# A change to a kernel

A Trainium2 kernel in Tile for eight cores. Each change is traced through the code before it is run; then its result is given, and at the end why.

## The inputs

From the reference program:

~~~python
kernel_name = 'mk_prb_d2_jaxref_r8_de883c'
~~~

The reference program's inputs, by name, type and shape, before any split over the cores:

~~~text
L0_attn_x: bfloat16 [32, 256, 128]
L0_attn_Wq: bfloat16 [128, 128]
L0_attn_bq: bfloat16 [128]
L0_attn_Wk: bfloat16 [128, 128]
L0_attn_bk: bfloat16 [128]
L0_attn_Wv: bfloat16 [128, 128]
L0_attn_bv: bfloat16 [128]
L0_attn_Wo: bfloat16 [128, 128]
L0_attn_bo: bfloat16 [128]
L0_ffn_gate_w: bfloat16 [8, 128]
L0_ffn_gate_b: bfloat16 [8]
L0_ffn_w1: bfloat16 [8, 512, 128]
L0_ffn_b1: bfloat16 [8, 512]
L0_ffn_w2: bfloat16 [8, 128, 512]
L0_ffn_b2: bfloat16 [8, 128]
L1_attn_W_qkv: bfloat16 [128, 384]
L1_attn_b_qkv: bfloat16 [384]
L1_attn_ln_w: bfloat16 [128]
L1_attn_ln_b: bfloat16 [128]
L1_ffn_shared_w1: bfloat16 [512, 128]
L1_ffn_shared_w2: bfloat16 [128, 512]
L1_ffn_experts_w1: bfloat16 [8, 512, 128]
L1_ffn_experts_w2: bfloat16 [8, 128, 512]
L1_ffn_gate_w: bfloat16 [8, 128]
~~~

## The kernel

This version passes the check below. Parts that the changes do not touch are left out, as marked.

~~~python
import contextlib
import numpy as np
import concourse.bass as bass
from concourse import mybir
BF = mybir.dt.bfloat16
HF = mybir.dt.float16
F32 = mybir.dt.float32
ALU = mybir.AluOpType
ACT = mybir.ActivationFunctionType
AX = mybir.AxisListType
RG = [list(range(8))]
ALL = ("core_a", "core_b", "hbm")
CAP = 64
def input_shard_spec():
    return {
        "L0_attn_x": (None, ALL, None),
        "L0_ffn_w1": (ALL, None, None),
        "L0_ffn_w2": (ALL, None, None),
        "L1_ffn_experts_w1": (ALL, None, None),
        "L1_ffn_experts_w2": (ALL, None, None),
    }
def _consts():
# ... lines 23 to 27 left out
    upper = p[:, None] < p[None]
    iota = np.broadcast_to(np.arange(1, CAP + 1)[None], (128, CAP))
    heads = (p[:, None] // 8 == np.arange(16)[None])
    ch = np.concatenate([ident, upper, iota, heads], axis=1).astype(np.float16)
    k, q = p[:, None], p[None]
    same = (k // 32 == q // 32)
# ... lines 34 to 37 left out
def kernel(tc, ins, outs):
    nc = tc.nc
    V, S, G, T, D = nc.vector, nc.scalar, nc.gpsimd, nc.tensor, nc.sync
    full = lambda t: t[tuple(slice(None) for _ in t.shape)]
    ins = {k: full(v) for k, v in ins.items()}
# ... lines 43 to 49 left out
    with st:
        sb = st.enter_context(tc.sbuf_pool(name="sb", bufs=1))
        wk = st.enter_context(tc.sbuf_pool(name="wk", bufs=2))
        ps = st.enter_context(tc.psum_pool(name="ps", bufs=2))
        dr = st.enter_context(tc.tile_pool(name="dr", bufs=1, space=bass.MemoryType.DRAM))
        def pst(shape, dt=F32, tag="mm"):
            return ps.tile(shape, dt, name="pt", tag=tag, bufs={"mm": 3, "sc": 2, "d": 1}[tag])
        epst = sb.tile([128, 1], F32, name="epst")
        V.memset(epst[:], 1e-5)
        warm = sb.tile([128, 1], F32, name="warm")
        S.activation(out=warm[:], in_=epst[:], func=ACT.Sqrt, bias=epst[:])
        x_sb = sb.tile([128, 8, 128], BF, name="x_sb")
# ... lines 62 to 64 left out
        ch = sb.tile([128, 272 + CAP], HF, name="ch")
        D.dma_start(out=ch[:], in_=ch_d[:, :])
        cf = sb.tile([128, 13], F32, name="cf")
        S.dma_start(out=cf[:], in_=cf_d[:, :])
        wnat = sb.tile([128, 4, 128], BF, name="wnat", tag="wnat")
        for i, n in ((1, "Wk"), (2, "Wv"), (0, "Wq"), (3, "Wo")):
            D.dma_start(out=wnat[:, i, :], in_=ins["L0_attn_" + n])
        bqk = sb.tile([128, 4], BF, name="bqk")
        D.dma_start(out=bqk[:, 1:2], in_=ins["L0_attn_bk"].unsqueeze(1))
        D.dma_start(out=bqk[:, 0:1], in_=ins["L0_attn_bq"].unsqueeze(1))
        rows = sb.tile([128, 5, 128], BF, name="rows")
        def bcast(q, dst, src):
            q.dma_start(out=dst, in_=src.unsqueeze(0).broadcast_to([128, src.shape[0]]))
        bcast(D, rows[:, 0, :], ins["L0_attn_bv"])
        wl = sb.tile([128, 24, 128], BF, name="wl", tag="wl")
        S.dma_start(out=wl[:, 0:4, :], in_=ins["L0_ffn_w1"].rearrange("e (n p) d -> p (e n) d", p=128))
        S.dma_start(out=wl[:, 4:8, :], in_=ins["L0_ffn_w2"].rearrange("e d (n p) -> d (e n) p", p=128))
        gnat = sb.tile([16, 128], BF, name="gnat")
        D.dma_start(out=gnat[0:8, :], in_=ins["L0_ffn_gate_w"])
        D.dma_start(out=gnat[8:16, :], in_=ins["L1_ffn_gate_w"])
        gb = sb.tile([128, 8], BF, name="gb")
        bcast(D, gb[:], ins["L0_ffn_gate_b"])
        b1n = sb.tile([32, 128], BF, name="b1n")
        D.dma_start(out=b1n[:], in_=ins["L0_ffn_b1"].rearrange("e (n p) -> (e n) p", p=128))
        b2p = sb.tile([128, 1024], BF, name="b2p")
        bcast(D, b2p[:], ins["L0_ffn_b2"].flatten())
        bcast(D, rows[:, 1, :], ins["L0_attn_bo"])
        bcast(D, rows[:, 2, :], ins["L1_attn_b_qkv"][256:384])
        bcast(D, rows[:, 3, :], ins["L1_attn_ln_w"])
        bcast(D, rows[:, 4, :], ins["L1_attn_ln_b"])
        D.dma_start(out=wl[:, 8:12, :], in_=ins["L1_ffn_experts_w1"].rearrange("e (n p) d -> p (e n) d", p=128))
        D.dma_start(out=wl[:, 12:16, :], in_=ins["L1_ffn_experts_w2"].rearrange("e d (n p) -> d (e n) p", p=128))
        D.dma_start(out=wl[:, 16:20, :], in_=ins["L1_ffn_shared_w1"].rearrange("(n p) d -> p n d", p=128))
        D.dma_start(out=wl[:, 20:24, :], in_=ins["L1_ffn_shared_w2"].rearrange("d (n p) -> d n p", p=128))
        pid = D.partition_id()
        wqkv = sb.tile([128, 384], BF, name="wqkv")
        D.dma_start(out=wqkv[:], in_=ins["L1_attn_W_qkv"])
        D.dma_start(out=bqk[:, 2:4], in_=ins["L1_attn_b_qkv"][0:256].rearrange("(n p) -> p n", p=128), allow_slow_non_contiguous=True)
        masks = sb.tile([128, 2, 128], F32, name="masks")
        D.dma_start(out=masks[:, 0, :], in_=own_d[:, :])
        D.dma_start(out=masks[:, 1, :], in_=halo_d[bass.ds(pid, 1), :, :].flatten_outer_dims())
        idh = ch[:, 0:128]
        upp = ch[:, 128:256]
        iot = ch[:, 256:256 + CAP]
        m8 = cf[:, 0:8]
        m4 = cf[:, 8:12]
        sl1 = cf[:, 12:13]
        idb = sb.tile([128, 128], BF, name="idb")
        V.tensor_copy(out=idb[:], in_=idh)
        hdb = sb.tile([128, 16], BF, name="hdb")
        V.tensor_copy(out=hdb[:], in_=ch[:, 256 + CAP:272 + CAP])
        oneh = sb.tile([128, 128], HF, name="oneh")
        G.memset(oneh[:], 1.0)
        class Norm:
            def __init__(self, src):
                self.src = src
                self.xn = sb.tile([128, 8, 128], HF, name="xn", tag="xn")
                self.xT = sb.tile([128, 1024], HF, name="xT", tag="xT")
                self.mv, self.rs, self.pt = {}, {}, {}
            def stats(self, h):
                stt = wk.tile([128, 4, 6], F32, name="stt", tag="stt")
                mv = self.mv[h] = wk.tile([128, 4, 2], F32, name="mv", tag="mv")
                for i in range(4):
                    V.bn_stats(out=stt[:, i, :], in_=self.src[:, 4 * h + i, :])
                for i in range(4):
                    V.bn_aggr(out=mv[:, i, :], in_=stt[:, i, :])
            def rstd(self, h):
                rs = self.rs[h] = wk.tile([128, 4], F32, name="rs", tag="rs")
                S.activation(out=rs[:], in_=self.mv[h][:, :, 1], func=ACT.Sqrt, bias=epst[:])
                V.reciprocal(out=rs[:], in_=rs[:])
            def apply(self, h, pool=()):
                pt = self.pt[h] = pst([128, 4, 128], HF)
                for i in range(4):
                    j = 4 * h + i
                    (G if i in pool else V).tensor_scalar(out=self.xn[:, j, :], in0=self.src[:, j, :], scalar1=self.mv[h][:, i, 0:1], scalar2=self.rs[h][:, i:i + 1], op0=ALU.subtract, op1=ALU.mult)
                for i in range(4):
                    T.transpose(out=pt[:, i, :], in_=self.xn[:, 4 * h + i, :], identity=idh)
            def evac(self, h, eng):
                dst = self.xT[:].rearrange("d (p j) -> d p j", j=8)[:, :, 4 * h:4 * h + 4]
                src = self.pt[h][:].rearrange("d j p -> d p j")
                if eng is S:
                    S.copy(out=dst, in_=src)
                else:
                    V.tensor_copy(out=dst, in_=src)
        wT = sb.tile([128, 4, 128], BF, name="wT")
        for i in (1, 2, 0, 3):
            pt = pst([128, 128], BF)
            T.transpose(out=pt[:], in_=wnat[:, i, :], identity=idb[:])
            S.copy(out=wT[:, i, :], in_=pt[:])
        wo4 = sb.tile([128, 4, 128], BF, name="wo4")
        for i in range(4):
            G.tensor_scalar(out=wo4[:, i, :], in0=wT[:, 3, :], scalar1=m4[:, i:i + 1], scalar2=None, op0=ALU.mult)
        bf32 = sb.tile([128, 4], F32, name="bf32")
        V.tensor_copy(out=bf32[:, 0:2], in_=bqk[:, 0:2])
        n0 = Norm(x_sb)
        n0.stats(0)
        n0.rstd(0)
        n0.stats(1)
        n0.rstd(1)
        n0.apply(0)
        n0.evac(0, S)
        n0.apply(1)
        n0.evac(1, V)
        xn0, xT0 = n0.xn, n0.xT
        K3 = sb.tile([128, 8192], HF, name="K3")
        kall = K3[:].rearrange("p (r f) -> p r f", r=8)
        w0all = sb.tile([128, 8, 1024], BF, name="w0all", tag="w0")
        vall_d = dr.tile([8, 128, 1024], HF, name="vall_d")
        w1_d = dr.tile([8, 128, 1024], BF, name="w1_d")
        xtd = dr.tile([8, 128, 1024], HF, name="xtd")
        od = [K3[:, 4096 * c:4096 * c + 4096].bitcast(BF).rearrange("p (r f) -> p r f", r=8) for c in range(2)]
        kmx = sb.tile([16, 8, 1], F32, name="kmx")
        cc = st.enter_context(tc.collective(replica_groups=RG, shared_outs=[K3[:], kmx[:], w0all[:], vall_d[:], w1_d[:], xtd[:]], sems=9))
        sems = list(cc.sems)
        def gather(out_ap, in_ap, pat):
            sem = sems.pop(0)
            inc = cc.remote_dma_broadcast_einops(out_ap, in_ap, remote_sem=sem, repeat=pat)
            cc.wait_inc(sem, inc, acquire=[out_ap])
        SB_, DR_ = "R p f -> S p R f", "R p f -> S R p f"
        ET = mybir.EngineType
        st.enter_context(tc.manual_schedule(engines={ET.PE, ET.Activation, ET.DVE, ET.Pool}))
        def gate_logits(xT, col):
            pt = pst([128, 64])
            xTs = xT[:].rearrange("d (p j) -> d j p", j=8)
            for j in range(8):
                T.matmul(out=pt[:, j * 8:(j + 1) * 8], lhsT=xTs[:, j, :], rhs=gT[:, col:col + 8], start=True, stop=True)
            return pt
        def rank(selh, gsz, name):
            pt = pst([128, 8, 8])
            T.matmul(out=pt[:].rearrange("p j e -> p (j e)"), lhsT=upp, rhs=selh[:].rearrange("p j e -> p (j e)"), start=True, stop=(gsz == 1))
            if gsz == 2:
                sv = selh[:].rearrange("p (a t) e -> p a t e", t=2)
                pv = pt[:].rearrange("p (a t) e -> p a t e", t=2)
                T.matmul(out=pv[:, :, 1, :], lhsT=oneh[:], rhs=sv[:, :, 0, :], start=False, stop=True)
            pe = sb.tile([128, 2, 8, 8], HF, name="pe_" + name, tag="pe")
            V.scalar_tensor_tensor(out=pe[:, 0, :, :], in0=pt[:], scalar=1.0, in1=selh[:], op0=ALU.add, op1=ALU.mult)
            return pe
        def rows_t(pe, ng, name):
            tp = pst([64, 2, 128], HF)
            ts = sb.tile([64, 2, 128], HF, name="ts_" + name, tag="ts")
            for k in range(ng):
                T.transpose(out=tp[:, k, :], in_=pe[:, k, :, :].rearrange("p j e -> p (j e)"), identity=idh)
            V.tensor_copy(out=ts[:, 0:ng, :], in_=tp[:, 0:ng, :])
            return ts
        def rows_bcast(ts, ng, gsz, dst, name):
            rd = dr.tile([ng, 8, 8, 128], HF, name="rd_" + name)
            for k in range(ng):
                D.dma_start(out=rd[k], in_=ts[:, k, :])
                for h in range(2):
                    src = rd[k].rearrange("(a h t) e c -> h a t e c", h=2, t=gsz)[h]
                    D.dma_start(out=dst[k][64 * h:64 * h + 64, :], in_=src.flatten().unsqueeze(0).broadcast_to([64, 4096]) if False else
                                src.rearrange("a t e c -> a (t e c)").unsqueeze(0).broadcast_to([64, 8 // (2 * gsz), gsz * 1024]))
        gT = sb.tile([128, 16], HF, name="gT")
        pt = pst([128, 16], BF)
        T.transpose(out=pt[:], in_=gnat[:], identity=idb[0:16, 0:16])
        V.tensor_copy(out=gT[:], in_=pt[:])
        b1T = sb.tile([128, 32], F32, name="b1T")
        pt = pst([128, 32], BF)
        T.transpose(out=pt[:], in_=b1n[:], identity=idb[0:32, 0:32])
        V.tensor_copy(out=b1T[:], in_=pt[:])
        kT = sb.tile([128, 1024], HF, name="kT", tag="kT")
        for h in range(2):
# ... lines 227 to 229 left out
            if h == 0:
                S.activation(out=kT[:, hs], in_=pt[:], func=ACT.Identity, bias=bf32[:, 1:2])
            else:
                V.tensor_scalar(out=kT[:, hs], in0=pt[:], scalar1=bf32[:, 1:2], scalar2=None, op0=ALU.add)
        gather(kall, kT[:], SB_)
        sq = sb.tile([128, 2, 1024], BF, name="sq", tag="E00")
        nrm = sb.tile([16, 2], F32, name="nrm")
        def norms_mm(k):
            pt = pst([16, 1024], tag="sc")
            for n in range(2):
                T.matmul(out=pt[:, n * 512:(n + 1) * 512], lhsT=hdb[:], rhs=sq[:, k, n * 512:(n + 1) * 512], start=True, stop=True)
            return pt
        def norms_max(k, pt):
            V.tensor_reduce(out=nrm[:, k:k + 1], in_=pt[:], axis=AX.X, op=ALU.max)
        S.activation(out=sq[:, 0, :], in_=kT[:], func=ACT.Square)
        qT = sb.tile([128, 1024], HF, name="qT", tag="qT")
        for h in range(2):
            hs = slice(h * 512, (h + 1) * 512)
            pt = pst([128, 512])
            T.matmul(out=pt[:], lhsT=wT[:, 0, :], rhs=xT0[:, hs], start=True, stop=True)
            S.activation(out=qT[:, hs], in_=pt[:], func=ACT.Identity, bias=bf32[:, 0:1])
        S.activation(out=sq[:, 1, :], in_=qT[:], func=ACT.Square)
        pt = gate_logits(xT0, 0)
        lg = sb.tile([128, 8, 8], F32, name="lg", tag="lg")
        V.tensor_tensor(out=lg[:], in0=pt[:].rearrange("p (i e) -> p i e", e=8), in1=gb[:].unsqueeze(1).broadcast_to([128, 8, 8]), op=ALU.add)
        mx = sb.tile([128, 8], F32, name="mx")
        V.tensor_reduce(out=mx[:], in_=lg[:], axis=AX.X, op=ALU.max)
        sel0 = sb.tile([128, 8, 8], HF, name="sel0", tag="sel")
        V.tensor_tensor(out=sel0[:], in0=lg[:], in1=mx[:].unsqueeze(2).broadcast_to([128, 8, 8]), op=ALU.is_equal)
        norms_max(0, norms_mm(0))
        gather(kmx[:], nrm[:, 0:1], SB_)
        pe0 = rank(sel0, 2, "l0")
        wtl = sb.tile([128, 24, 128], BF, name="wtl")
        def wt_transpose(h, eng):
            pt = pst([128, 512], BF)
            for i in range(4):
                T.transpose(out=pt[:, i * 128:(i + 1) * 128], in_=wl[:, 4 * h + i, :], identity=idb[:])
            dst = wtl[:, 4 * h:4 * h + 4, :].rearrange("p n d -> p (n d)")
            if eng is S:
                S.copy(out=dst, in_=pt[:])
            else:
                V.tensor_copy(out=dst, in_=pt[:])
        wt_transpose(0, S)
        wt_transpose(1, S)
        gather(w0all[:], wtl[:, 0:8, :].rearrange("p n d -> p (n d)"), SB_)
        qbd = sb.tile([128, 32, 2, 8, 16], HF, name="qbd", tag="qbd")
        qv = qT[:].rearrange("p (b s q j) -> p b s q j", s=4, q=2, j=4)
        def qbd_build(qh, j):
            V.tensor_scalar(out=qbd[:, :, qh, j, :].rearrange("p b (s j) -> p b s j", j=4), in0=qv[:, :, :, qh, :], scalar1=m8[:, j:j + 1], scalar2=None, op0=ALU.mult)
        for j in range(8):
            qbd_build(0, j)
        vt = sb.tile([128, 8, 128], HF, name="vt", tag="vt")
        for h in range(2):
            pt = pst([128, 512])
            for i in range(4):
                T.matmul(out=pt[:, i * 128:(i + 1) * 128], lhsT=xT0[:, (4 * h + i) * 128:(4 * h + i + 1) * 128], rhs=wT[:, 2, :], start=True, stop=True)
            V.tensor_tensor(out=vt[:, 4 * h:4 * h + 4, :], in0=pt[:].rearrange("p (i d) -> p i d", d=128), in1=rows[:, 0:1, :].broadcast_to([128, 4, 128]), op=ALU.add)
        gather(vall_d[:], vt[:].rearrange("p n d -> p (n d)"), DR_)
        norms_max(1, norms_mm(1))
# ... lines 289 to 292 left out
        kre = sb.tile([128, 32, 256], HF, name="kre", tag="kre")
        for c in range(4):
            V.tensor_copy(out=kre[:, 8 * c:8 * c + 8, :].rearrange("p b (r s) -> p b r s", s=32),
                          in_=kall.rearrange("p r (b s) -> p b r s", s=32)[:, 8 * c:8 * c + 8, :, :])
            if c == 0:
                V.tensor_reduce(out=nrm[:, 0:1], in_=kmx[:], axis=AX.XY, op=ALU.max)
                uns = sb.tile([16, 1], HF, name="uns")
                V.tensor_scalar(out=uns[:], in0=nrm[:, 0:1], scalar1=nrm[:, 1:2], scalar2=6400.0, op0=ALU.mult, op1=ALU.is_gt)
                pt = pst([128, 1])
                T.matmul(out=pt[:], lhsT=oneh[0:16, :], rhs=uns[:], start=True, stop=True)
                esc = sb.tile([128, 1], F32, name="esc")
                V.tensor_scalar(out=esc[:], in0=pt[:], scalar1=0.5, scalar2=None, op0=ALU.is_lt)
        vall = sb.tile([128, 2, 4, 1024], HF, name="vall", tag="vall")
        for R in range(8):
            D.dma_start(out=vall[32 * (R % 4):32 * (R % 4) + 32, R // 4, :, :], in_=vall_d[R].rearrange("(b4 s) f -> s b4 f", s=32))
        pb0 = sb.tile([128, 4096], HF, name="pb0", tag="pb0")
        rows_bcast(ts0, 1, 2, [pb0], "l0")
        vv = vall[:].rearrange("p k b4 (i d) -> p k b4 i d", d=128)
        x1 = sb.tile([128, 8, 128], F32, name="x1")
        P0t = sb.tile([128, 4096], HF, name="P0t")
        xp0 = sb.tile([128, 8, 4, CAP], HF, name="xp0")
        y0 = sb.tile([128, 8, 2, 128], HF, name="y0", tag="wl")
        def l0_dispatch(r):
            P0 = P0t[:].rearrange("p (j e s) -> p j e s", j=8, e=8)
            pe = pe0
            if r:
                pe = sb.tile([128, 2, 8, 8], HF, name="per", tag="per")
                V.tensor_scalar(out=pe[:, 0], in0=pe0[:, 0], scalar1=float(-CAP * r), scalar2=None, op0=ALU.add)
            def build(j):
                if isinstance(j, slice):
                    V.tensor_tensor(out=P0t[:].rearrange("p (n s) -> p n s", s=CAP), in0=iot.unsqueeze(1).broadcast_to([128, 64, CAP]),
                                    in1=pe[:, 0].rearrange("p j e -> p (j e)").unsqueeze(2).broadcast_to([128, 64, CAP]), op=ALU.is_equal)
                    return
                V.tensor_tensor(out=P0[:, j, :, :], in0=iot.unsqueeze(1).broadcast_to([128, 8, CAP]),
                                in1=pe[:, 0, j, :].unsqueeze(2).broadcast_to([128, 8, CAP]), op=ALU.is_equal)
            def one(a, eng=None):
                pt = pst([128, 512])
                for t in range(2):
                    j = 2 * a + t
                    T.matmul(out=pt[:], lhsT=xn0[:, j, :], rhs=P0[:, j, :, :].rearrange("p e s -> p (e s)"), start=(t == 0), stop=(t == 1))
                (V.tensor_copy if eng is None else eng.copy)(out=xp0[:, :, a, :], in_=pt[:].rearrange("d (e s) -> d e s", s=CAP))
            return build, one
        def l0_steps(r):
            steps = []
            st_ = {}
            def up(e, hp_):
                def mm():
                    pt = st_[e, hp_] = pst([128, 2, 256])
                    for k in range(2):
                        hb = 2 * hp_ + k
                        T.matmul(out=pt[:, k, :], lhsT=w0all[:, e, hb * 128:(hb + 1) * 128], rhs=xp0[:, e, :, :].rearrange("d a s -> d (a s)"), start=True, stop=not r)
                        if r:
                            T.matmul(out=pt[:, k, :], lhsT=b1n[:], rhs=idb[0:32, e * 4 + hb:e * 4 + hb + 1].broadcast_to([32, 256]), start=False, stop=True)
                def ev():
                    if hp_ == 0:
                        st_[e] = wk.tile([128, 4, 256], BF, name="h0", tag="h0")
                    h0, pt = st_[e], st_[e, hp_]
                    if r:
                        if hp_ == 0:
                            S.activation(out=h0[:, 0:2, :], in_=pt[:], func=ACT.Relu)
                        else:
                            V.tensor_scalar(out=h0[:, 2:4, :], in0=pt[:], scalar1=0.0, scalar2=None, op0=ALU.max)
                        return
                    for k in range(2):
                        hb = 2 * hp_ + k
                        bb = b1T[:, e * 4 + hb:e * 4 + hb + 1]
                        if hp_ == 0:
                            S.activation(out=h0[:, hb, :], in_=pt[:, k, :], func=ACT.Relu, bias=bb)
                        else:
                            V.tensor_scalar(out=h0[:, hb, :], in0=pt[:, k, :], scalar1=bb, scalar2=0.0, op0=ALU.add, op1=ALU.max)
                return mm, ev
            def down(e):
                def mm():
                    h0 = st_[e]
                    pt = st_[e, 2] = pst([128, 2, 128])
                    for a in range(2):
                        for hb in range(4):
                            T.matmul(out=pt[:, a, :], lhsT=h0[:, hb, a * 128:(a + 1) * 128], rhs=w0all[:, e, 512 + hb * 128:512 + (hb + 1) * 128], start=(hb == 0), stop=(hb == 3))
                def ev():
                    if r:
                        S.copy(out=y0[:, e, :, :], in_=st_[e, 2][:])
                        return
                    V.tensor_tensor(out=y0[:, e, :, :], in0=st_[e, 2][:], in1=b2p[:, e * 128:(e + 1) * 128].unsqueeze(1).broadcast_to([128, 2, 128]), op=ALU.add)
                return mm, ev
            for e in range(8):
                steps += [up(e, 0), up(e, 1)]
                if e:
                    steps.append(down(e - 1))
            steps.append(down(7))
            def mask():
                V.tensor_scalar(out=P0t[:], in0=pb0[:], scalar1=float(-CAP * r), scalar2=sl1, op0=ALU.add, op1=ALU.is_equal)
            def comb(a):
                def mm():
                    PTv = P0t[:].rearrange("p (a t e c) -> p a t e c", a=2, t=2, e=8)
                    pp = st_["c", a] = pst([128, 2, 512], tag="sc")
                    for t in range(2):
                        for e in range(8):
                            for h in range(2):
                                T.matmul(out=pp[:, h, t * 128:t * 128 + 128], lhsT=PTv[64 * h:64 * h + 64, a, t, e, :], rhs=y0[64 * h:64 * h + 64, e, a, :], start=(e == 0), stop=(e == 7))
                def ev():
                    V.tensor_tensor(out=x1[:, 4 * a:4 * a + 4, :].rearrange("p (h t) d -> p h (t d)", h=2), in0=st_["c", a][:, :, 0:256],
                                    in1=x1[:, 4 * a:4 * a + 4, :].rearrange("p (h t) d -> p h (t d)", h=2), op=ALU.add)
                return mm, ev
            return steps, mask, [comb(0), comb(1)]
        E = [sb.tile([128, 32, 256], BF, name=f"E{c}", tag=f"E{c // 2}{c % 2}") for c in range(3)]
        E.append(K3[:].bitcast(BF).rearrange("p (b f) -> p b f", f=256))
        hT = sb.tile([128, 4, 2, 512], HF, name="hT")
        R_sb = sb.tile([128, 4, 256], BF, name="R_sb")
        sps, dpt, hps = {}, {}, {}
        mone = sb.tile([128, 1], F32, name="mone")
        G.memset(mone[:], -1.0)
        def scores(n, shift=None):
            qh, kh, bq = n // 16, n // 8 % 2, n % 8
            sp = sps[n] = pst([128, 2, 4, 128], tag="sc")
            for b4 in range(4):
                b = 4 * bq + b4
                for g in range(2):
                    T.matmul(out=sp[:, g, b4, :], lhsT=kre[64 * g:64 * g + 64, b, 128 * kh:128 * kh + 128],
                             rhs=qbd[64 * g:64 * g + 64, b, qh, :, :].rearrange("p h q -> p (h q)"), start=True, stop=shift is None)
                    if shift is not None:
                        T.matmul(out=sp[:, g, b4, :], lhsT=idb[:], rhs=shift[:, g, :], start=False, stop=True)
        def expo(n, scale=None):
            scale = esc[:] if scale is None else scale
            c, bq = n // 8, n % 8
            Ec = E[c]
            S.activation(out=Ec[:, 4 * bq:4 * bq + 4, :].rearrange("p b (g c) -> p g b c", g=2), in_=sps.pop(n)[:], func=ACT.Exp, scale=scale)
            if n % 8 != 7:
                sm2 = wk.tile([128, 2, 256], BF, name="sm2", tag="sm2", bufs=3)
                G.tensor_tensor(out=sm2[:], in0=Ec[:, 4 * bq:4 * bq + 2, :], in1=Ec[:, 4 * bq + 2:4 * bq + 4, :], op=ALU.add)
                sps[-n - 1] = sm2
        def dsum(n):
            c, bq = n // 8, n % 8
            if bq == 0:
                dpt[c] = pst([128, 256], tag="d")
            if n % 8 != 7:
                sm2 = sps.pop(-n - 1)
                src = [sm2[:, t, :] for t in range(2)]
            else:
                src = [E[c][:, 4 * bq + t, :] for t in range(4)]
            for t, m in enumerate(src):
                T.matmul(out=dpt[c][:], lhsT=idb[:], rhs=m, start=(bq == 0 and t == 0), stop=(bq == 7 and t == len(src) - 1))
        def recip(c):
            dcl = sb.tile([128, 256], F32, name="dcl", tag="wnat")
            V.tensor_copy(out=dcl[:], in_=dpt[c][:])
            G.tensor_tensor(out=R_sb[:, c, :], in0=dcl[:], in1=mone[:].broadcast_to([128, 256]), op=ALU.pow)
        def mul(c, q, eng=None):
            (eng or V).tensor_tensor(out=E[c][:, 4 * q:4 * q + 4, :].bitcast(HF), in0=E[c][:, 4 * q:4 * q + 4, :],
                                     in1=R_sb[:, c:c + 1, :].broadcast_to([128, 4, 256]), op=ALU.mult)
        def av(qh, q, eng):
            if q % 2 == 0:
                hps[qh] = pst([128, 8, 64])
            hp = hps[qh]
            for b4 in range(4):
                b = 4 * q + b4
                for kh in range(2):
                    for g in range(4):
                        T.matmul(out=hp[32 * g:32 * g + 32, b % 8, :], lhsT=vv[:, kh, b4, q, 32 * g:32 * g + 32],
                                 rhs=E[2 * qh + kh][:, b, 64 * g:64 * g + 64].bitcast(HF), start=(kh == 0), stop=(kh == 1), tile_position=(0, 32 * g))
            if q % 2:
                dst = hT[:, :, qh, :].rearrange("p h (b q) -> p h b q", q=16)[:, :, 4 * q - 4:4 * q + 4, :]
                src = hp[:].rearrange("p b (h q) -> p h b q", q=16)
                if eng is S:
                    S.copy(out=dst, in_=src)
                else:
                    V.tensor_copy(out=dst, in_=src)
        wops = {}
        def wo(qh):
            pt = wops[qh] = pst([128, 4, 128])
            for i in range(4):
                for hh in range(4):
                    T.matmul(out=pt[:, i, :], lhsT=hT[:, hh, qh, :].rearrange("k (p j) -> k j p", j=4)[:, i, :], rhs=wo4[:, hh, :], start=(hh == 0), stop=(hh == 3))
        def wo_add(qh):
            V.tensor_tensor(out=x1[:, 4 * qh:4 * qh + 4, :], in0=wops[qh][:], in1=x1[:, 4 * qh:4 * qh + 4, :], op=ALU.add)
        flg = sb.tile([128, 2], HF, name="flg")
        fmx = sb.tile([128, 1], F32, name="fmx")
        V.tensor_reduce(out=fmx[:], in_=pe0[:, 0], axis=AX.XY, op=ALU.max)
        def flag(src, n, name):
            fi = sb.tile([1, 1], mybir.dt.int32, name=name)
            fs = sb.tile([1, 1], F32, name=name + "s")
            box = []
            def mm():
                box.append(pst([1, n]))
                T.matmul(out=box[0][:], lhsT=oneh[:, 0:1], rhs=src, start=True, stop=True)
            return fi, [mm, lambda: V.tensor_reduce(out=fs[:], in_=box[0][:], axis=AX.X, op=ALU.add),
                        lambda: V.tensor_copy(out=fi[:], in_=fs[:])]
        def flag_value(fi):
            return nc.values_load(fi[0:1, 0:1], min_val=0, max_val=4096)
        def l0_flag():
            V.tensor_scalar(out=flg[:, 0:1], in0=fmx[:], scalar1=CAP + 0.5, scalar2=None, op0=ALU.is_gt)
            V.tensor_scalar(out=flg[:, 1:2], in0=esc[:], scalar1=0.5, scalar2=None, op0=ALU.is_lt)
            return flag(flg[:], 2, "fi0")
        def l0_safe(combs):
            G.tensor_tensor(out=x1[:], in0=x_sb[:], in1=rows[:, 1:2, :].broadcast_to([128, 8, 128]), op=ALU.add)
            for c in range(4):
                for n in range(8 * c, 8 * c + 8):
                    scores(n)
                    V.tensor_reduce(out=E[c][:, n % 8, :].rearrange("p (g c) -> p g c", g=2), in_=sps.pop(n)[:].rearrange("p g b c -> p g c b"), axis=AX.X, op=ALU.max)
                V.tensor_reduce(out=R_sb[:, c, :], in_=E[c][:, 0:8, :].rearrange("p n c -> p c n"), axis=AX.X, op=ALU.max)
                G.tensor_scalar(out=R_sb[:, c, :], in0=R_sb[:, c, :], scalar1=-1.0, scalar2=None, op0=ALU.mult)
                for n in range(8 * c, 8 * c + 8):
                    scores(n, R_sb[:, c, :].rearrange("p (g c) -> p g c", g=2))
                    expo(n, 1.0)
                    dsum(n)
                recip(c)
                for q in range(8):
                    mul(c, q, G)
            for qh in range(2):
                for q in range(8):
                    av(qh, q, S)
            for r in range(4):
                if r:
                    build, one = l0_dispatch(r)
                    build(slice(0, 8))
                    for a in range(4):
                        one(a, S)
                    steps, mask, combs = l0_steps(r)
                    for mm, ev in steps:
                        mm()
                        ev()
                    G.tensor_tensor(out=y0[:], in0=y0[:], in1=b2p[:].rearrange("p (e d) -> p e d", e=8).unsqueeze(2).broadcast_to([128, 8, 2, 128]), op=ALU.add)
                    mask()
                for mm, ev in combs:
                    mm()
                    ev()
            for qh in range(2):
                wo(qh)
                wo_add(qh)
        p0_build, p0_apply = l0_dispatch(0)
        steps, mask0, combs = l0_steps(0)
        n1 = Norm(x1)
        scores(0)
        for j in range(3):
            p0_build(j)
        pend = None
        for n in range(32):
            if n < 31:
                scores(n + 1)
            expo(n)
            if pend:
                pend()
                pend = None
            if n > 1:
                dsum(n - 2)
            if n % 8 == 1 and n > 8:
                recip(n // 8 - 1)
            if n >= 10:
                c, q = (n - 10) // 8, (n - 10) % 8
                mul(c, q)
                if c == 1 and q:
                    av(0, q - 1, V)
                if c == 2 and q == 0:
                    av(0, 7, V)
            if n < 5:
                p0_build(3 + n)
            if 2 <= n < 10:
                qbd_build(1, n - 2)
            if 3 <= n < 7:
                p0_apply(n - 3)
            if n == 7:
                G.tensor_tensor(out=x1[:], in0=x_sb[:], in1=rows[:, 1:2, :].broadcast_to([128, 8, 128]), op=ALU.add)
                V.tensor_copy(out=bf32[:, 2:4], in_=bqk[:, 2:4])
            if n == 28:
                mask0()
            if n == 11:
                fi0, fsteps = l0_flag()
            if 12 <= n < 15:
                fsteps.pop(0)()
            if n == 14:
                gather(w1_d[:], wtl[:, 8:16, :].rearrange("p n d -> p (n d)"), DR_)
            if n >= 8 and steps:
                mm, pend = steps.pop(0)
                mm()
        pend()
        S.activation(out=warm[:], in_=warm[:], func=ACT.Sqrt, bias=epst[:])
        dsum(30)
        dsum(31)
        assert not steps
        combs[0][0]()
        wo(0)
        recip(3)
        mul(2, 6)
        mul(2, 7)
        for q in range(8):
            mul(3, q, G if q in (3, 6) else V)
        for q in range(8):
            av(1, q, S)
            if q == 1:
                combs[1][0]()
        combs[0][1]()
        wo_add(0)
        combs[1][1]()
        wo(1)
        wo_add(1)
        with tc.If(flag_value(fi0) > 0):
            l0_safe(combs)
        n1.stats(0)
        n1.stats(1)
        n1.rstd(0)
        n1.rstd(1)
        S.activation(out=warm[:], in_=warm[:], func=ACT.Silu)
        n1.apply(0)
        n1.evac(0, S)
        n1.apply(1)
        n1.evac(1, S)
        w1all = sb.tile([128, 8, 1024], BF, name="w1all", tag="w0")
        D.dma_start(out=w1all[:], in_=w1_d[:].rearrange("r p f -> p r f"))
        xn1, xT1 = n1.xn, n1.xT
        kv1 = sb.tile([128, 2, 1024], HF, name="kv1", tag="vall")
        q1 = sb.tile([128, 1024], HF, name="q1", tag="qT")
        hal = sb.tile([128, 3, 1024], HF, name="hal", tag="qbd")
        gather(xtd[:], xT1[:], DR_)
        D.dma_start(out=hal[:, 2, :], in_=xtd[bass.ds((pid + 7) % 8, 1), :, :].flatten_outer_dims())
        def proj(w, dst, h, src, eng):
            hs = slice(h * 512, (h + 1) * 512)
            pt = pst([128, 512])
            T.matmul(out=pt[:], lhsT=wqkv[:, w * 128:(w + 1) * 128], rhs=src[:, hs], start=True, stop=True)
            if eng is S:
                S.activation(out=dst[:, hs], in_=pt[:], func=ACT.Identity, bias=bf32[:, 2 + w:3 + w])
            else:
                V.tensor_scalar(out=dst[:, hs], in0=pt[:], scalar1=bf32[:, 2 + w:3 + w], scalar2=None, op0=ALU.add)
        def vproj(dst, h, src, eng):
            hs = slice(h * 512, (h + 1) * 512)
            pt = pst([128, 512])
            for i in range(4):
                T.matmul(out=pt[:, i * 128:(i + 1) * 128], lhsT=src[:, (4 * h + i) * 128:(4 * h + i + 1) * 128], rhs=wqkv[:, 256:384], start=(i == 0), stop=False)
            T.matmul(out=pt[:], lhsT=oneh[0:1, :], rhs=rows[0:1, 2:3, :].broadcast_to([1, 4, 128]), start=False, stop=True)
            if eng is S:
                S.copy(out=dst[:, hs], in_=pt[:])
            else:
                V.tensor_copy(out=dst[:, hs], in_=pt[:])
        pt = gate_logits(xT1, 8)
        proj(1, kv1[:, 0, :], 0, xT1, S)
        proj(1, kv1[:, 0, :], 1, xT1, S)
        lg2 = sb.tile([128, 8, 8], F32, name="lg2", tag="lg")
        V.tensor_copy(out=lg2[:].rearrange("p i e -> p (i e)"), in_=pt[:])
        mx8 = sb.tile([128, 8, 8], F32, name="mx8")
        for i in range(8):
            V.max(out=mx8[:, i, :], in_=lg2[:, i, :])
        sel1 = sb.tile([128, 8, 8], HF, name="sel1", tag="sel")
        V.tensor_tensor(out=sel1[:], in0=lg2[:], in1=mx8[:, :, 1:2].broadcast_to([128, 8, 8]), op=ALU.is_ge)
        pe1 = rank(sel1, 1, "l1")
        d12 = sb.tile([128, 8], F32, name="d12")
        gt = sb.tile([128, 8, 8], F32, name="gt")
        def gates_a():
            V.tensor_tensor(out=d12[:], in0=mx8[:, :, 0], in1=mx8[:, :, 1], op=ALU.add)
            V.tensor_scalar(out=gt[:], in0=lg2[:], scalar1=2.0, scalar2=None, op0=ALU.mult)
            V.tensor_tensor(out=gt[:], in0=gt[:], in1=d12[:].unsqueeze(2).broadcast_to([128, 8, 8]), op=ALU.subtract)
            S.activation(out=gt[:], in_=gt[:], func=ACT.Tanh, scale=0.5)
        def gates_b():
            V.tensor_scalar(out=gt[:], in0=gt[:], scalar1=0.5, scalar2=0.5, op0=ALU.mult, op1=ALU.add)
            V.tensor_tensor(out=pe1[:, 1, :, :], in0=gt[:], in1=sel1[:], op=ALU.mult)
            V.tensor_reduce(out=of1[:, 0:1], in_=pe1[:, 0], axis=AX.XY, op=ALU.max)
            V.tensor_scalar(out=of1[:, 1:2], in0=of1[:, 0:1], scalar1=CAP + 0.5, scalar2=None, op0=ALU.is_gt)
            rows_bcast(rows_t(pe1, 2, "l1"), 2, 1, [pb1, gb1], "l1")
        of1 = sb.tile([128, 2], HF, name="of1")
        Bt = [K3] + [sb.tile([128, 8192], HF, name=f"B{k}", tag=f"E{k // 2}{k % 2}") for k in range(3)]
# ... lines 649 to 655 left out
        def l1_dispatch(r, between=None):
            pe = pe1
            if r:
                pe = sb.tile([128, 2, 8, 8], HF, name="per", tag="per")
                V.tensor_scalar(out=pe[:, 0], in0=pe1[:, 0], scalar1=float(-CAP * r), scalar2=None, op0=ALU.add)
            def build(j):
                V.tensor_tensor(out=P1[:, j, :, :], in0=iot.unsqueeze(1).broadcast_to([128, 8, CAP]),
                                in1=pe[:, 0, j, :].unsqueeze(2).broadcast_to([128, 8, CAP]), op=ALU.is_equal)
            if between:
                build(0)
            for j in range(8):
# ... lines 667 to 672 left out
                if j < 6:
                    S.copy(out=xp1[:, :, j, :], in_=pt[:].rearrange("d (e s) -> d e s", s=CAP))
                else:
                    V.tensor_copy(out=xp1[:, :, j, :], in_=pt[:].rearrange("d (e s) -> d e s", s=CAP))
                if between:
                    between(j)
        h1t = sb.tile([128, 2, 4, 512], BF, name="h1t", tag="kre")
        def l1_up(e):
            h1 = h1t[:, e % 2]
            for hp_ in range(2):
                pp = pst([128, 2, 512], tag="sc")
                for k in range(2):
                    hb = 2 * hp_ + k
                    T.matmul(out=pp[:, k, :], lhsT=w1all[:, e, hb * 128:(hb + 1) * 128], rhs=xp1[:, e, :, :].rearrange("d a s -> d (a s)"), start=True, stop=True)
                S.activation(out=h1[:, 2 * hp_:2 * hp_ + 2, :], in_=pp[:], func=ACT.Silu)
        def l1_down(e):
            h1 = h1t[:, e % 2]
            pt = pst([128, 4, 128])
            for a in range(4):
                for hb in range(4):
                    T.matmul(out=pt[:, a, :], lhsT=h1[:, hb, a * 128:(a + 1) * 128], rhs=w1all[:, e, 512 + hb * 128:512 + (hb + 1) * 128], start=(hb == 0), stop=(hb == 3))
            V.tensor_copy(out=y1[:, e, :, :], in_=pt[:])
        def l1_mask(r):
            V.tensor_scalar(out=PT1, in0=pb1, scalar1=float(-CAP * r), scalar2=sl1, op0=ALU.add, op1=ALU.is_equal)
            for a in range(4):
                G.tensor_tensor(out=PT1[:, 1024 * a:1024 * a + 1024], in0=PT1[:, 1024 * a:1024 * a + 1024], in1=gb1[:, 1024 * a:1024 * a + 1024], op=ALU.mult)
        def comb_mm(c):
            PTw = PT1.rearrange("p (a e c) -> p a e c", a=4, e=8)
            pp = pst([128, 2, 512], tag="sc")
            for t in range(2):
                for e in range(8):
                    for h in range(2):
                        T.matmul(out=pp[:, h, t * 128:t * 128 + 128], lhsT=PTw[64 * h:64 * h + 64, 2 * c + t, e, :], rhs=y1[64 * h:64 * h + 64, e, 2 * c + t, :], start=(e == 0), stop=(e == 7))
            return pp
        def comb_add(c, pp, dst):
            x2c = x2[:, 4 * c:4 * c + 4, :].rearrange("p (t h) d -> p h t d", h=2)
            V.tensor_tensor(out=dst.rearrange("p (t h) d -> p h t d", h=2), in0=pp[:, :, 0:256].rearrange("p h (t d) -> p h t d", t=2), in1=x2c, op=ALU.add)
# ... lines 710 to 730 left out
        def shared_up(hb):
            pp = pst([128, 1024], tag="sc")
            for n in range(2):
                T.matmul(out=pp[:, n * 512:(n + 1) * 512], lhsT=wtl[:, 16 + hb, :], rhs=xT1[:, n * 512:(n + 1) * 512], start=True, stop=True)
            S.activation(out=hs_[:, hb, :], in_=pp[:], func=ACT.Silu)
        def shared_down(h):
            pt = pst([128, 4, 128])
            for i in range(4):
                for hb in range(4):
                    T.matmul(out=pt[:, i, :], lhsT=hs_[:, hb, :].rearrange("k (p j) -> k j p", j=8)[:, 4 * h + i, :], rhs=wtl[:, 20 + hb, :], start=(hb == 0), stop=(hb == 3))
            V.tensor_tensor(out=x2[:, 4 * h:4 * h + 4, :], in0=pt[:], in1=x1[:, 4 * h:4 * h + 4, :], op=ALU.add)
            G.tensor_tensor(out=x2[:, 4 * h:4 * h + 4, :], in0=x2[:, 4 * h:4 * h + 4, :], in1=rows[:, 4:5, :].broadcast_to([128, 4, 128]), op=ALU.add)
        def between(j):
            if j == 0:
# ... lines 745 to 749 left out
            if j == 5:
                proj(0, q1, 0, xT1, S)
            if j == 6:
                gates_b()
            if j == 7:
                proj(0, q1, 1, xT1, S)
        l1_dispatch(0, between)
        ao = sb.tile([128, 8, 128], HF, name="ao", tag="vt")
        aT = sb.tile([128, 1024], HF, name="aT", tag="kT")
        ops = {}
        def core_a(k):
            sp = pst([128, 2, 2, 128])
            for ii in range(2):
                sl = slice((2 * k + ii) * 128, (2 * k + ii + 1) * 128)
                T.matmul(out=sp[:, ii, 0, :], lhsT=kv1[:, 0, sl], rhs=q1[:, sl], start=True, stop=True)
                T.matmul(out=sp[:, ii, 1, :], lhsT=hal[:, 0, sl], rhs=q1[:, sl], start=True, stop=True)
            sm = wk.tile([128, 2, 2, 128], HF, name="sm", tag="sm")
            V.tensor_tensor(out=sm[:], in0=sp[:], in1=masks[:].unsqueeze(1).broadcast_to([128, 2, 2, 128]), op=ALU.mult)
            ops["sm", k] = sm
        def core_b(k):
            if k % 2 == 0:
                ops["o"] = pst([128, 4, 128], tag="d")
            op, sm = ops["o"], ops.pop(("sm", k))
            for ii in range(2):
                sl = slice((2 * k + ii) * 128, (2 * k + ii + 1) * 128)
                T.matmul(out=op[:, 2 * (k % 2) + ii, :], lhsT=kv1[:, 1, sl], rhs=sm[:, ii, 0, :], start=True, stop=False)
                T.matmul(out=op[:, 2 * (k % 2) + ii, :], lhsT=hal[:, 1, sl], rhs=sm[:, ii, 1, :], start=False, stop=True)
            if k % 2:
                V.tensor_copy(out=aT[:, 256 * k - 256:256 * k + 256].rearrange("d (i t) -> d i t", t=128), in_=op[:])
        def core_t(h):
            pt = pst([128, 4, 128], HF)
            for i in range(4):
                T.transpose(out=pt[:, i, :], in_=aT[:].rearrange("d (p j) -> d j p", j=8)[:, 4 * h + i, :], identity=idh)
            V.tensor_copy(out=ao[:, 4 * h:4 * h + 4, :], in_=pt[:])
        mvs = sb.tile([128, 8, 2], F32, name="mvs")
        rsb = sb.tile([128, 8], F32, name="rsb")
        mhalf = sb.tile([128, 4], F32, name="mhalf")
        G.memset(mhalf[:], -0.5)
        def norm_stats(h):
            stt = wk.tile([128, 4, 6], F32, name="stt", tag="stt")
            for i in range(4):
                V.bn_stats(out=stt[:, i, :], in_=ao[:, 4 * h + i, :])
            for i in range(4):
                V.bn_aggr(out=mvs[:, 4 * h + i, :], in_=stt[:, i, :])
        def norm_rstd(h):
            h4 = slice(4 * h, 4 * h + 4)
            G.tensor_scalar(out=rsb[:, h4], in0=mvs[:, h4, 1], scalar1=1e-5, scalar2=None, op0=ALU.add)
            G.tensor_tensor(out=rsb[:, h4], in0=rsb[:, h4], in1=mhalf[:], op=ALU.pow)
        def norm_apply(h):
            hs4 = slice(4 * h, 4 * h + 4)
            for i in range(4):
                j = 4 * h + i
                V.tensor_scalar(out=ao[:, j, :], in0=ao[:, j, :], scalar1=mvs[:, j, 0:1], scalar2=rsb[:, j:j + 1], op0=ALU.subtract, op1=ALU.mult)
            V.tensor_tensor(out=ao[:, hs4, :], in0=ao[:, hs4, :], in1=rows[:, 3:4, :].broadcast_to([128, 4, 128]), op=ALU.mult)
            G.tensor_tensor(out=x2[:, hs4, :], in0=ao[:, hs4, :], in1=x2[:, hs4, :], op=ALU.add)
        l1_up(0)
        for e in range(8):
            if e < 7:
                l1_up(e + 1)
            if e == 1:
                proj(1, hal[:, 0, :], 0, hal[:, 2, :], S)
                proj(1, hal[:, 0, :], 1, hal[:, 2, :], S)
                vproj(hal[:, 1, :], 0, hal[:, 2, :], V)
                vproj(hal[:, 1, :], 1, hal[:, 2, :], V)
            if e == 2:
                fi1, fsteps = flag(of1[:, 1:2], 1, "fi1")
            if 2 <= e < 5:
                fsteps.pop(0)()
            if e in (2, 3):
                core_a(2 * e - 4)
                core_a(2 * e - 3)
            l1_down(e)
            if e in (2, 3):
# ... lines 823 to 841 left out
        cc.wait_inc(osem, ready.ins.remote_sem_inc(), block_collective=True)
        ob = [sb.tile([128, 4, 128], BF, name=f"ob{c}", tag=("xn", "xT")[c]) for c in range(2)]
# ... lines 844 to 847 left out
        for c in range(2):
            for q in range(4):
                (D if q % 2 else S).dma_start(out=ov[:, q, :, 4 * c:4 * c + 4, :].rearrange("b r j d -> b r (j d)"), in_=od[c].rearrange("(b q) r f -> q b r f", q=4)[q])
~~~

## The check

Each version is built for the chip and then run in the instruction-level simulator with its race detector on. The run must end, and the outputs must be finite and agree with the reference within bounds. A version can fail by a data race, a semaphore race, a deadlock, NaN or inf, wrong values, a read of memory that it has not written, or a refusal by the build. The simulator fills memory that was never written with NaN and refuses most reads of bytes that still belong to an earlier tile. Tile gives a tile its slot at its first write; tiles of one tag take their slots in the order in which the code first writes them, while other ready work may be reordered; a deadlock over slots is found when the kernel is built.

## Change 1, to the kernel above

~~~diff
--- before.py
+++ after.py
@@ -116,27 +116,33 @@
         oneh = sb.tile([128, 128], HF, name="oneh")
         G.memset(oneh[:], 1.0)
         class Norm:
-            def __init__(self, src):
+            def __init__(self, src, xtag="xn"):
                 self.src = src
-                self.xn = sb.tile([128, 8, 128], HF, name="xn", tag="xn")
+                self.xn = sb.tile([128, 8, 128], HF, name="xn", tag=xtag)
                 self.xT = sb.tile([128, 1024], HF, name="xT", tag="xT")
-                self.mv, self.rs, self.pt = {}, {}, {}
+                self.pt = {}
+                self.stt = [sb.tile([128, 4, 6], F32, name="stt", tag=f"stt{h}") for h in range(2)]
+                self.mv = [sb.tile([128, 4, 2], F32, name="mv", tag=f"mv{h}") for h in range(2)]
+                self.rs = [sb.tile([128, 4], F32, name="rs", tag=f"rs{h}") for h in range(2)]
             def stats(self, h):
-                stt = wk.tile([128, 4, 6], F32, name="stt", tag="stt")
-                mv = self.mv[h] = wk.tile([128, 4, 2], F32, name="mv", tag="mv")
+                stt, mv = self.stt[h], self.mv[h]
                 for i in range(4):
                     V.bn_stats(out=stt[:, i, :], in_=self.src[:, 4 * h + i, :])
                 for i in range(4):
                     V.bn_aggr(out=mv[:, i, :], in_=stt[:, i, :])
             def rstd(self, h):
-                rs = self.rs[h] = wk.tile([128, 4], F32, name="rs", tag="rs")
+                rs = self.rs[h]
                 S.activation(out=rs[:], in_=self.mv[h][:, :, 1], func=ACT.Sqrt, bias=epst[:])
                 V.reciprocal(out=rs[:], in_=rs[:])
-            def apply(self, h, pool=()):
-                pt = self.pt[h] = pst([128, 4, 128], HF)
+            def apply(self, h):
+                self.scale(h)
+                self.transpose(h)
+            def scale(self, h):
                 for i in range(4):
                     j = 4 * h + i
-                    (G if i in pool else V).tensor_scalar(out=self.xn[:, j, :], in0=self.src[:, j, :], scalar1=self.mv[h][:, i, 0:1], scalar2=self.rs[h][:, i:i + 1], op0=ALU.subtract, op1=ALU.mult)
+                    V.tensor_scalar(out=self.xn[:, j, :], in0=self.src[:, j, :], scalar1=self.mv[h][:, i, 0:1], scalar2=self.rs[h][:, i:i + 1], op0=ALU.subtract, op1=ALU.mult)
+            def transpose(self, h):
+                pt = self.pt[h] = pst([128, 4, 128], HF)
                 for i in range(4):
                     T.transpose(out=pt[:, i, :], in_=self.xn[:, 4 * h + i, :], identity=idh)
             def evac(self, h, eng):
@@ -399,8 +405,6 @@
         hT = sb.tile([128, 4, 2, 512], HF, name="hT")
         R_sb = sb.tile([128, 4, 256], BF, name="R_sb")
         sps, dpt, hps = {}, {}, {}
-        mone = sb.tile([128, 1], F32, name="mone")
-        G.memset(mone[:], -1.0)
         def scores(n, shift=None):
             qh, kh, bq = n // 16, n // 8 % 2, n % 8
             sp = sps[n] = pst([128, 2, 4, 128], tag="sc")
@@ -433,8 +437,8 @@
                 T.matmul(out=dpt[c][:], lhsT=idb[:], rhs=m, start=(bq == 0 and t == 0), stop=(bq == 7 and t == len(src) - 1))
         def recip(c):
             dcl = sb.tile([128, 256], F32, name="dcl", tag="wnat")
-            V.tensor_copy(out=dcl[:], in_=dpt[c][:])
-            G.tensor_tensor(out=R_sb[:, c, :], in0=dcl[:], in1=mone[:].broadcast_to([128, 256]), op=ALU.pow)
+            V.reciprocal(out=dcl[:], in_=dpt[c][:])
+            V.tensor_copy(out=R_sb[:, c, :], in_=dcl[:])
         def mul(c, q, eng=None):
             (eng or V).tensor_tensor(out=E[c][:, 4 * q:4 * q + 4, :].bitcast(HF), in0=E[c][:, 4 * q:4 * q + 4, :],
                                      in1=R_sb[:, c:c + 1, :].broadcast_to([128, 4, 256]), op=ALU.mult)
@@ -517,9 +521,13 @@
             for qh in range(2):
                 wo(qh)
                 wo_add(qh)
+            n1_first()
         p0_build, p0_apply = l0_dispatch(0)
         steps, mask0, combs = l0_steps(0)
-        n1 = Norm(x1)
+        def n1_first():
+            n1.stats(0)
+            n1.rstd(0)
+            n1.scale(0)
         scores(0)
         for j in range(3):
             p0_build(j)
@@ -569,28 +577,27 @@
         assert not steps
         combs[0][0]()
         wo(0)
+        combs[1][0]()
+        mul(2, 6, G)
+        mul(2, 7, G)
         recip(3)
-        mul(2, 6)
-        mul(2, 7)
         for q in range(8):
-            mul(3, q, G if q in (3, 6) else V)
+            mul(3, q, G if q == 7 else V)
+        n1 = Norm(x1, "qT")
         for q in range(8):
             av(1, q, S)
-            if q == 1:
-                combs[1][0]()
         combs[0][1]()
         wo_add(0)
         combs[1][1]()
+        n1_first()
         wo(1)
         wo_add(1)
         with tc.If(flag_value(fi0) > 0):
             l0_safe(combs)
-        n1.stats(0)
         n1.stats(1)
-        n1.rstd(0)
+        n1.transpose(0)
         n1.rstd(1)
         S.activation(out=warm[:], in_=warm[:], func=ACT.Silu)
-        n1.apply(0)
         n1.evac(0, S)
         n1.apply(1)
         n1.evac(1, S)
@@ -598,7 +605,7 @@
         D.dma_start(out=w1all[:], in_=w1_d[:].rearrange("r p f -> p r f"))
         xn1, xT1 = n1.xn, n1.xT
         kv1 = sb.tile([128, 2, 1024], HF, name="kv1", tag="vall")
-        q1 = sb.tile([128, 1024], HF, name="q1", tag="qT")
+        q1 = sb.tile([128, 1024], HF, name="q1", tag="xn")
         hal = sb.tile([128, 3, 1024], HF, name="hal", tag="qbd")
         gather(xtd[:], xT1[:], DR_)
         D.dma_start(out=hal[:, 2, :], in_=xtd[bass.ds((pid + 7) % 8, 1), :, :].flatten_outer_dims())
@@ -786,7 +793,7 @@
         mhalf = sb.tile([128, 4], F32, name="mhalf")
         G.memset(mhalf[:], -0.5)
         def norm_stats(h):
-            stt = wk.tile([128, 4, 6], F32, name="stt", tag="stt")
+            stt = sb.tile([128, 4, 6], F32, name="stt", tag=f"stt{h}")
             for i in range(4):
                 V.bn_stats(out=stt[:, i, :], in_=ao[:, 4 * h + i, :])
             for i in range(4):
~~~

### Trace

1. The diff, hunk by hunk.
 - `Norm`: `xtag` picks the tag of `xn`. `stt`, `mv` and `rs` move from pool `wk` (bufs 2) to `sb` tags `stt0/1`, `mv0/1`, `rs0/1`. `apply` splits into `scale` (DVE) and `transpose` (PE, one "mm" bank). The Pool option goes.
 - `mone` and its memset go.
 - `recip`: DVE reciprocal from the "d" bank into `dcl`, then a DVE copy to `R_sb`.
 - `l0_safe` ends with `n1_first()`; `n1_first` is defined and the early `Norm(x1)` is removed.
 - Tail: `combs[1][0]()` moves up to follow `wo(0)`; `mul(2, 6)`, `mul(2, 7)` and `mul(3, 7)` go to Pool, `mul(3, 3)` and `mul(3, 6)` to DVE. `n1 = Norm(x1, "qT")`, and `n1_first()` runs before `wo(1)`.
 - After the If: `stats(1)`, `transpose(0)`, `rstd(1)`.
 - `q1` moves from tag "qT" to "xn".
 - `norm_stats`: `stt` comes from `sb`, tag `stt{h}`.

2. Names and arguments. `n1_first` reads `n1`, assigned in `kernel` before its first call. `l0_safe` calls `n1_first`, defined before the If runs. Printed calls `n0.apply(0)`, `n0.apply(1)`, `n1.apply(1)` pass no `pool`. No printed line other than `recip` used `mone`; `mhalf` is a separate tile. The left-out lines cannot be checked for it.

3. Space. `stt` is 96 B, `mv` 32 B, `rs` 16 B per partition, two slots each before and two tags each after. `mone` disappears. "qT" and "xn" both hold 2048 B (1024 fp16). Growth is not positive.

4. Do the new bufs=1 tags reuse a live tile? `stt0`: n0, then n1 at `n1_first`, then `norm_stats(0)`. n0's `mv[0]` and `rs[0]` are last read in `n0.apply(0)`, long before `n1_first`. n1's `stt[0]` is rewritten in the If and dead afterwards, before `norm_stats(0)`. `mvs` and `rsb` are separate tiles. Each successor is first written after its predecessor's last printed use.

5. Tag "qT": `qT` is read by `ACT.Square` and by `qbd_build(1, n - 2)` for n = 2 to 9. The next tile is `n1.xn`, first written by `scale(0)` after n = 31. Does the fallback read `qT`? `l0_safe` calls `scores`, which reads `kre` and `qbd`, both complete. `qT` is dead there, and no printed tile follows `n1.xn` in that tag.

6. Tag "xn": `n0.xn` is read by `one(a, S)` inside `l0_safe`, through `lhsT=xn0[:, j, :]`. If n1 had kept this tag, `scale(0)` ahead of the If would have needed a slot still wanted by a later read. `xtag` "qT" removes that. `q1` is first written by `proj(0, q1, 0, ...)` inside `between(5)`, after the If. `ob0` follows, built after the `core_a` reads of `q1`. The order n0.xn, q1, ob0 has no cycle on the printed lines. "xT" keeps its order: n1's `xT` is first written by `evac` after the If, as before, after all `xT0` reads.

7. Is `x1[:, 0:4]` final when `n1_first` reads it? `stats(0)` reads columns 0 to 3. `comb(0)` writes `x1[:, 4*a:4*a+4]` with a = 0, that is 0:4; `comb(1)` writes 4:8; `wo_add(0)` writes 0:4; `wo_add(1)` writes 4:8. The order is `combs[0][1]()`, `wo_add(0)`, `combs[1][1]()`, `n1_first()`. Half 0 is complete, and the later `wo_add(1)` touches only 4:8. `stats(1)` waits until after the If.

8. Does a taken If leave stale statistics? `l0_safe` recomputes all of `x1` and ends with `n1_first()`, so `mv[0]`, `rs[0]` and `xn[:, 0:4]` are rewritten in the same tiles. `transpose(0)` comes after the If and reads whichever version stands. `n1_first` allocates no PSUM, so no bank is held across the If. In the fallback the Sqrt follows Exp; the Trainium skill (ScalarE: Activation LUTs) says the compiler back end puts a table load before each activation that needs one.

9. PSUM, tag "sc": each tile is 2×512 fp32, 4 KiB, two banks; two slots make four banks, "mm" three, "d" one, eight in all. `combs[0][0]` takes the slot of `scores(30)`, `combs[1][0]` that of `scores(31)`; their readers `expo(30)` and `expo(31)` were issued earlier and depend on nothing later. Both slots stay held until `combs[0][1]` and `combs[1][1]`, with no "sc" request between. `comb` reads `P0t` from `mask0()` at n = 28 and `y0`, whose last evacuation is the `pend()` after the loop, given `assert not steps`.

10. Tag "mm": `wops[0]` is held to `wo_add(0)`; `hps[1]` takes four tiles in turn (q = 0, 2, 4, 6), each evacuated by `S.copy` at odd q. With three slots, one held, two rotate. Then `wo(1)` takes one. After the If, `pt[0]` and `pt[1]` are live together at most, with `wops[1]` released by `wo_add(1)`. No slot cycle appears.

11. `recip`: dpt[c] is PSUM fp32 [128, 256], the only tensor input, read by DVE, written as fp32 into SBUF; legal. `dcl` is 1024 B in "wnat", equal to `wnat`'s 4×128 bf16. The copy reads what DVE just wrote; the Trainium skill (VectorE: DVE Perf Modes) warns that same-engine read-after-write needs a semaphore, and Tile tracks this dependency on `dcl` and emits it. `dpt[2]` is closed by `dsum(23)` at n = 25, before `recip(2)` at n = 25. `dsum(31)` precedes `recip(3)`. The reciprocal of a positive sum matches the earlier power of -1.

12. Pool `mul`: `E[c]` and `R_sb` are SBUF, so Pool's ban on PSUM is not touched. `mul(2, 6, G)` needs R_sb[2], written at n = 25. `mul(3, 7, G)` needs R_sb[3], from `recip(3)` placed before it. `av(1, 6)` and `av(1, 7)` read those results and wait on them. Blocks 4q to 4q+4 are disjoint between engines.

13. In-order queues: ACT finishes the `av(1)` copies and then `rstd(0)`, which needs DVE's `bn_aggr`, which needs `wo_add(0)`, which needs PE's early `wo(0)`. DVE's `reciprocal` waits on ACT; ACT waits on `av(1)`; `av(1)` waits on DVE and Pool multiplications issued earlier. PE's `wo(1)` needs only `hT`. Every edge points backwards in program order, so there is no cycle.

14. Semaphores: every `gather` keeps its place in the sequence, so `sems.pop(0)` gives the same assignment. No wait was removed.

15. Weighing. No fault follows from the printed lines. The riskiest access is the early `scale(0)` before the conditional fallback; tag "qT" protects `xn0`, and the closing `n1_first()` in `l0_safe` refreshes half 0. The residue is left-out code using `mone` or tag "qT". The forecast is a pass.

Verdict before the run: it passes the check (chance of passing: 88 in 100).

### Result

The version passed the check.

## Why change 1 passed

A near version deadlocked:

~~~text
concourse.bass_interp.DeadlockException: Deadlock detected!
Tile w1all_4355 (needed by I-4356, InstDMACopy from kernel.py::605) is waiting for a slot of tag 'w0' of pool 'sb' (bufs=1); all of that tag's slots are held by w0all_229.
Tile xn_1460 (needed by I-1745, InstTensorScalarPtr from kernel.py::143) is waiting for a slot of tag 'xn' (without tag= or offset=, a tile's tag is its name) of pool 'sb' (bufs=1); all of that tag's slots are held by xn_180.
If the tiles on a line above must be live at the same time, raise bufs= for their tag or give some of them another tag.
[cut]
~~~

From that version to this one:

~~~diff
--- before.py
+++ after.py
@@ -117,7 +117,7 @@
         G.memset(oneh[:], 1.0)
         class Norm:
-            def __init__(self, src):
+            def __init__(self, src, xtag="xn"):
                 self.src = src
-                self.xn = sb.tile([128, 8, 128], HF, name="xn", tag="xn")
+                self.xn = sb.tile([128, 8, 128], HF, name="xn", tag=xtag)
                 self.xT = sb.tile([128, 1024], HF, name="xT", tag="xT")
                 self.pt = {}
@@ -584,5 +584,5 @@
         for q in range(8):
             mul(3, q, G if q == 7 else V)
-        n1 = Norm(x1)
+        n1 = Norm(x1, "qT")
         for q in range(8):
             av(1, q, S)
@@ -606,5 +606,5 @@
         xn1, xT1 = n1.xn, n1.xT
         kv1 = sb.tile([128, 2, 1024], HF, name="kv1", tag="vall")
-        q1 = sb.tile([128, 1024], HF, name="q1", tag="qT")
+        q1 = sb.tile([128, 1024], HF, name="q1", tag="xn")
         hal = sb.tile([128, 3, 1024], HF, name="hal", tag="qbd")
         gather(xtd[:], xT1[:], DR_)
~~~

The riskiest place is the early `n1_first()`, because `n1.scale(0)` now writes `n1.xn` before `with tc.If(flag_value(fi0) > 0)`. Inside that If, `l0_safe` still reads the layer-0 tile through `lhsT=xn0[:, j, :]`. Tag "xn" has one slot, so `n1.xn` in that tag would need the slot before a read that comes later in the code and itself precedes the slot's release.

`n1 = Norm(x1, "qT")` breaks this. The previous holder, `qT`, has its last printed reads in `qbd_build(1, n - 2)`, finished at n = 9, and the fallback's `scores` reads `kre` and `qbd`, not `qT`. `q1` moves to "xn" and is first written in `between`, after the If.

The near version differs only in these tags. Its message names `xn_1460`, needed by I-1745, an `InstTensorScalarPtr`, the form of `scale`'s `V.tensor_scalar`, waiting for tag 'xn' held by `xn_180`, the earlier tile. The `w0` line, `w1all_4355` against `w0all_229`, is different in order: `w0all` is read in the fallback's `up` and `down`, and `w1all` is first written after it, so it is likely a consequence of the stalled If.

The rule (a bufs=1 tag gives its slot only after the holder's last access) is from the message and the stated Tile behaviour.

The trace in hindsight. The forecast was right. Step 6 decided it, with step 5 clearing the new tag.

Step 9 holds on a recount: `combs[0][0]` takes the slot of `scores(30)`, and the 24 steps run one per n from n = 8 to n = 31, so the last evacuation is the `pend()` after the loop.



Step 10 agrees with the code too; step 13's "needs only `hT`" passes over `wo4`, which `wo(1)` also reads and which was written long before. Steps 2, 6 and 15 rested partly on left-out lines (`mone`, `between`, `ob0`); the pass settles those doubts in the simulator. Chip behaviour: not run.

To carry over. When a write to a bufs=1 tile is moved ahead of a conditional block, check whether that block still reads the tag's previous holder, and do the same for every tile whose tag is swapped in exchange.
